# A change to a kernel

A Trainium2 kernel in Tile for eight cores. Each change is traced through the code before it is run; then its result is given, and at the end why.

## The inputs

From the reference program:

~~~python
kernel_name = 'mk_vit_tower_cls_d1_tok_img512_r4_693f46'
~~~

The reference program's inputs, by name, type and shape, before any split over the cores:

~~~text
x: bfloat16 [128, 64, 64, 128]
cls_tok: bfloat16 [1, 1, 128]
L0_tok_conv_w: bfloat16 [3, 3, 1, 128]
L0_tok_conv_b: bfloat16 [128]
L0_attn_W_proj: bfloat16 [128, 128, 4]
L0_attn_W_filt: bfloat16 [128, 128, 3]
L0_ffn_Wg: bfloat16 [128, 8]
L0_ffn_W1: bfloat16 [8, 128, 512]
L0_ffn_b1: bfloat16 [8, 512]
L0_ffn_W2: bfloat16 [8, 512, 128]
L0_ffn_b2: bfloat16 [8, 128]
L0_ffn_ln_g: bfloat16 [128]
L0_ffn_ln_b: bfloat16 [128]
L0_ffn_out_g: bfloat16 [128]
L0_ffn_out_b: bfloat16 [128]
~~~

## The kernel

This version passes the check below.

~~~python
import contextlib
import numpy as np
import concourse.bass as bass
from concourse import mybir
from concourse.libnrt import PhysicalAddress, logical_to_physical_core_id, get_dma_mask_from_physical
BF = mybir.dt.bfloat16
F32 = mybir.dt.float32
U32 = mybir.dt.uint32
ALU = mybir.AluOpType
ACTF = mybir.ActivationFunctionType
EPS = 1e-5
NPAIR = 8
BATCHES = [(0, 1), (2, 3), (4, 5), (6,), (7,)]
XPAIRS = 4
NCTX = 3
NFFN = 8
SHIFT = 0.25
def input_shard_spec():
    return {"x": (("core_a", "core_b", "hbm"), None, None, None)}
def _bf16(a):
    import ml_dtypes
    return np.ascontiguousarray(np.asarray(a, np.float64).astype(np.float32).astype(ml_dtypes.bfloat16))
def _constants():
    R = np.zeros((2, 64, 3, 2, 8))
    for i in range(2):
        for dy in range(3):
            for oy in range(8):
                lo, hi = 8 * oy - 1 + dy, 8 * oy + 6 + dy
                R[i, max(lo, 0):min(hi, 63) + 1, dy, i, oy] = 1.0 / 64
    R = R.reshape(128, 48)
    t = np.arange(64)[:, None]
    w = np.pi * (2 * np.arange(64)[None, :] + 1) / 128
    C, S = np.cos(t * w), np.sin(t * w)
    def blk(m):
        z = np.zeros((128, 128))
        z[:64, :64] = m
        z[64:, 64:] = m
        return z
    fwd = np.stack([blk(C - S), blk(C), blk(-S)], 1)
    inv = np.stack([blk((C - S).T), blk(-S.T), blk(-C.T)], 1) / 64
    half = 64
    tt = np.arange(65)[:, None]
    fr = 10000.0 ** (-np.arange(half) / half)
    phi = tt * fr[None, :]
    pe = np.concatenate([np.sin(phi), np.cos(phi)], 1)
    Gr, Gi = C.T @ pe[:64], -S.T @ pe[:64]
    dup = lambda g: np.concatenate([g, g], 0).T
    G = np.stack([dup(Gr), dup(Gi - Gr), dup(Gr + Gi),
                  np.concatenate([pe[1:], pe[1:]], 0).T,
                  np.repeat(pe[:1], 128, 0).T], 1)
    ident = np.eye(128)[:, None, :]
    cb = np.concatenate([R.reshape(128, 1, 48).reshape(128, 48), ident.reshape(128, 128),
                         fwd.reshape(128, 384), inv.reshape(128, 384)], 1)
    return _bf16(cb), np.ascontiguousarray(G.reshape(128, 640).astype(np.float32))
class Sched:
    CROSS, SAME = 0.2, 0.12
    def __init__(self):
        self.t = dict(PE=0.0, ACT=0.0, DVE=0.0, POOL=0.0, SP=0.0)
        self.written, self.read = {}, {}
        self.held = set()
        self.streams = []
        self.n = 0
    @staticmethod
    def names(aps):
        return [a if isinstance(a, str) else a.name for a in aps]
    def lag(self, ev, eng):
        t, e = ev
        if e != eng:
            return t + self.CROSS
        return t + (0.0 if e in ("PE", "SP") else self.SAME)
    def earliest(self, op):
        eng = op.eng
        s = self.t[eng]
        for n in op.ins:
            s = max(s, self.lag(self.written[n], eng) if n in self.written and n not in self.held else 1e9)
        for n in op.outs:
            if n in self.written:
                s = max(s, self.lag(self.written[n], eng))
            if n in self.read:
                s = max(s, self.lag(self.read[n], eng))
        return s
    def commit(self, op):
        s = self.earliest(op)
        e = s + op.dur
        print('PRED', op.eng, '%.3f %.3f' % (s, op.dur), op.outs[0] if op.outs else '-')
        self.t[op.eng] = e
        for n in op.ins:
            if e > self.read.get(n, (0, ""))[0]:
                self.read[n] = (e, op.eng)
        for n in op.outs:
            self.written[n] = (e, op.eng)
        op.fn()
    def add(self, gen, prio):
        self.streams.append([gen, prio if isinstance(prio, list) else [prio], None])
    def step(self, s, value=None):
        try:
            s[2] = s[0].send(value)
        except StopIteration:
            s[2] = None
            self.streams.remove(s)
    def issue(self, s):
        for op in s[2]:
            self.commit(op)
        self.step(s)
    def run(self):
        for s in list(self.streams):
            self.step(s)
        while self.streams:
            moved = True
            while moved:
                moved = False
                for s in list(self.streams):
                    r = s[2]
                    if isinstance(r, Queue) and r.items:
                        self.step(s, r.items.pop(0))
                        moved = True
            best = None
            for s in self.streams:
                r = s[2]
                if isinstance(r, Queue):
                    continue
                if isinstance(r, Alloc):
                    if not r.pool.free:
                        continue
                    est = self.t[r.eng]
                    for n in r.ins:
                        est = max(est, self.lag(self.written[n], r.eng) if n in self.written and n not in self.held else 1e9)
                    f = min(r.pool.free, key=self.free_at)
                    est = max(est, self.free_at(f) + self.CROSS)
                else:
                    est = self.earliest(r[0])
                if est > 1e8:
                    continue
                key = (round(est, 3), s[1][0])
                if best is None or key < best[0]:
                    best = (key, s)
            assert best is not None, [(type(s[2]).__name__, s[1][0]) for s in self.streams]
            s = best[1]
            r = s[2]
            if isinstance(r, Alloc):
                f = min(r.pool.free, key=self.free_at)
                r.pool.free.remove(f)
                self.step(s, f)
                assert isinstance(s[2], list)
            self.issue(s)
    def free_at(self, tile):
        n = tile[:].name
        return max(self.read.get(n, (0, ""))[0], self.written.get(n, (0, ""))[0])
class Queue:
    def __init__(self, items=()):
        self.items = list(items)
    def put(self, v):
        self.items.append(v)
class Pool:
    def __init__(self, tiles):
        self.free = list(tiles)
    def put(self, t):
        self.free.append(t)
class Alloc:
    def __init__(self, pool, eng, *ins):
        self.pool, self.eng, self.ins = pool, eng, Sched.names(ins)
class Op:
    def __init__(self, eng, dur, outs, ins, fn):
        self.eng, self.dur, self.fn = eng, dur, fn
        self.outs, self.ins = Sched.names(outs), Sched.names(ins)
def kernel(tc, ins, outs):
    nc = tc.nc
    out = outs[0]
    x = ins["x"]
    cb_np, G_np = _constants()
    cb_d = nc.inline_tensor(cb_np, name="const_bf")
    G_d = nc.inline_tensor(G_np, name="const_g")
    PE, ACT, DVE, POOL, SP = nc.tensor, nc.scalar, nc.vector, nc.gpsimd, nc.sync
    sched = Sched()
    def size(ap):
        n = 1
        for d in ap.shape[1:]:
            n *= d
        return n
    def mm(o, lhsT, rhs, start=True, stop=True, f32=False):
        return Op("PE", max(25, size(rhs) / 1.9 * (4 if f32 else 1)) / 1000, [o], [lhsT, rhs],
                  lambda: PE.matmul(o, lhsT=lhsT, rhs=rhs, start=start, stop=stop))
    def transpose(o, i, ident):
        return Op("PE", 0.07, [o], [i], lambda: PE.transpose(o, i, ident))
    def copy(o, i):
        return [Op("ACT", (51 + 0.833 * size(o)) / 1000, [o], [i], lambda: ACT.copy(out=o, in_=i))]
    def act(o, i, func, **kw):
        return [Op("ACT", (51 + 0.833 * size(o)) / 1000, [o], [i], lambda: ACT.activation(out=o, in_=i, func=func, **kw))]
    def aps(*a):
        return [v for v in a if v is not None and not isinstance(v, (int, float))]
    def dve(name, o, dur=None, reads=(), **kw):
        n = size(o)
        ptr = any(k.startswith("scalar") and v is not None and not isinstance(v, (int, float)) for k, v in kw.items())
        rd = [v for k, v in kw.items() if k in ("in0", "in1", "in_", "in_max", "in_values", "scalar", "scalar1", "scalar2")]
        return [Op("DVE", (65 + 60 * ptr + 1.04 * n) / 1000 if dur is None else dur, [o], aps(*rd), lambda: getattr(DVE, name)(out=o, **kw))]
    def pool(name, o, dur, **kw):
        rd = [v for k, v in kw.items() if k in ("in0", "in1", "in_", "scalar1", "scalar2")]
        return [Op("POOL", dur, [o], aps(*rd), lambda: getattr(POOL, name)(out=o, **kw))]
    with contextlib.ExitStack() as es:
        cpool = es.enter_context(tc.tile_pool(name="const", bufs=1))
        ppool = es.enter_context(tc.tile_pool(name="psum", bufs=1, space=bass.MemoryType.PSUM))
        counter = [0]
        def T(shape, dtype, name):
            return cpool.tile(shape, dtype, name=name)
        def make(n, shape, dtype, name, where=cpool):
            return Pool([where.tile(shape, dtype, name=f"{name}{i}") for i in range(n)])
        ps_s = make(2, [128, 512], F32, "pss", ppool)
        ps_m = make(2, [128, 512], F32, "psm", ppool)
        ps_h = make(2, [128, 512], F32, "psh", ppool)
        ps_o = make(2, [128, 512], F32, "pso", ppool)
        xt = [T([128, 16, 128], BF, f"x{i}") for i in range(4 * XPAIRS)]
        dma = [1.1]
        def moved(tile, nbytes):
            n = tile[:].name
            dma[0] = max(dma[0], sched.read.get(n, (0, ""))[0] + 1.5) + nbytes / 330e3
            sched.written[n] = (dma[0] + 1.6, "SP")
        def load_quarter(p, q):
            t = xt[4 * (p % XPAIRS) + q]
            SP.dma_start(out=t[:], in_=x[2 * p:2 * p + 2, :, 16 * q:16 * q + 16, :].rearrange("i y x c -> (i y) x c"))
            moved(t, 128 * 4096)
        cb = T([128, 944], BF, "cb")
        rows = T([9, 128], BF, "rows")
        rows2 = T([2, 128], BF, "rows2")
        convb = T([1, 128], BF, "convb")
        ACT.dma_start(out=rows[:], in_=ins["L0_tok_conv_w"].rearrange("a b o c -> (a b o) c"))
        ACT.dma_start(out=cb[:], in_=cb_d[:, :])
        moved(cb, 128 * 1888)
        ACT.dma_start(out=convb[:], in_=ins["L0_tok_conv_b"].rearrange("(o c) -> o c", o=1))
        ACT.dma_start(out=rows2[0:1, :], in_=ins["L0_ffn_ln_g"].rearrange("(o c) -> o c", o=1))
        ACT.dma_start(out=rows2[1:2, :], in_=ins["L0_ffn_ln_b"].rearrange("(o c) -> o c", o=1))
        for q in range(4):
            load_quarter(0, q)
        Rm = cb[:, 0:48]
        ident = cb[:, 48:176]
        fwd = [cb[:, 176 + 128 * k:176 + 128 * (k + 1)] for k in range(3)]
        inv = [cb[:, 560 + 128 * k:560 + 128 * (k + 1)] for k in range(3)]
        ACT.preload_act_table(ACTF.Gelu_apprx_tanh)
        mhalf = T([128, 4], F32, "mhalf")
        POOL.memset(mhalf[:], -0.5)
        S_pool = make(NCTX, [128, 15, 16, 8], BF, "S")
        for st in S_pool.free:
            POOL.memset(st[:, 9:15], 0.0)
        b1r = T([1, 8, 512], BF, "b1r")
        POOL.dma_start(out=b1r[:], in_=ins["L0_ffn_b1"].rearrange("(o e) h -> o e h", o=1))
        Wg = T([128, 8], BF, "Wg")
        POOL.dma_start(out=Wg[:], in_=ins["L0_ffn_Wg"][:, :])
        b2 = T([8, 128], BF, "b2")
        POOL.dma_start(out=b2[:], in_=ins["L0_ffn_b2"][:, :])
        og = T([128, 128], BF, "og")
        POOL.dma_start(out=og[:], in_=ins["L0_ffn_out_g"][:].partition_broadcast(128))
        ob = T([128, 128], BF, "ob")
        POOL.dma_start(out=ob[:], in_=ins["L0_ffn_out_b"][:].partition_broadcast(128))
        iota = T([128, 8], F32, "iota")
        POOL.iota(iota[:], pattern=[[1, 8]], base=0, channel_multiplier=0, allow_small_or_imprecise_dtypes=True)
        sched.t["POOL"] = 7.0
        sched.t["ACT"] = 4.0
        Wf = T([128, 384], BF, "Wf")
        SP.dma_start(out=Wf[:], in_=ins["L0_attn_W_filt"].rearrange("w v s -> w (v s)"))
        moved(Wf, 2 ** 17)
        Wp = T([128, 512], BF, "Wp")
        SP.dma_start(out=Wp[:], in_=ins["L0_attn_W_proj"].rearrange("w v s -> w (v s)"))
        moved(Wp, 2 ** 17)
        clsb = T([128, 128], BF, "clsb")
        SP.dma_start(out=clsb[:], in_=ins["cls_tok"][0, 0, :].partition_broadcast(128))
        moved(clsb, 2 ** 16)
        G = T([128, 5, 128], F32, "G")
        SP.dma_start(out=G[:], in_=G_d[:, :].rearrange("p (f k) -> p f k", f=5))
        moved(G, 128 * 2560)
        W1 = [T([128, 4, 512], BF, f"W1_{g}") for g in range(2)]
        W2 = [T([128, 4, 4, 128], BF, f"W2_{g}") for g in range(2)]
        for g in range(2):
            e0, e1 = 4 * g, 4 * g + 4
            SP.dma_start(out=W1[g][:], in_=ins["L0_ffn_W1"][e0:e1].rearrange("e c h -> c e h"))
            moved(W1[g], 2 ** 19)
        for q in range(4):
            load_quarter(1, q)
        for g in range(2):
            e0, e1 = 4 * g, 4 * g + 4
            SP.dma_start(out=W2[g][:].rearrange("p e k d -> p e (k d)"),
                         in_=ins["L0_ffn_W2"][e0:e1].rearrange("e (p k) d -> p e (k d)", k=4))
            moved(W2[g], 2 ** 19)
        for p in range(2, XPAIRS):
            for q in range(4):
                load_quarter(p, q)
        ones = T([1, 128], BF, "ones")
        DVE.memset(ones[:], 1.0)
        ones_s = T([1, 128], BF, "ones_s")
        DVE.memset(ones_s[:], 1.0 / (128 * SHIFT))
        bgm = T([128, 128], F32, "bgm")
        DVE.memset(bgm[:], 1.0 / 128)
        sched.t["DVE"] = 1.0
        for n, t in ((rows, 3.0), (convb, 7.0), (rows2, 9.0), (mhalf, 2.0), (iota, 7.0), (ones, 1.0), (ones_s, 1.0), (bgm, 1.0), (b1r, 9.0), (Wg, 9.0), (b2, 9.0), (og, 9.0), (ob, 9.0)):
            sched.written[n[:].name] = (t, "SP")
        cols = T([128, 9], F32, "cols")
        cols2 = T([128, 2], F32, "cols2")
        lng, lnb = cols2[:, 0:1], cols2[:, 1:2]
        wk15 = T([128, 5, 3], F32, "wk15")
        diag = [T([128, 9, 128], BF, "diag0"), T([128, 6, 128], BF, "diag1")]
        diag_g = T([128, 128], BF, "diag_g")
        identf = T([128, 128], F32, "identf")
        Ff = T([128, 3, 3, 128], F32, "Ff")
        Ft = T([128, 2, 3, 128], F32, "Ft")
        Wgh = T([128, 2, 8], BF, "Wgh")
        bg = T([128, 1], F32, "bg")
        bgb = T([128, 128], BF, "bgb")
        W1f = [T([128, 512], BF, f"W1f{e}") for e in range(8)]
        Wf32 = T([128, 3, 128], F32, "Wf32")
        Wg32 = T([128, 8], F32, "Wg32")
        Wgf = T([128, 8], F32, "Wgf")
        held = [diag[0][:].name, diag[1][:].name, Ff[:].name, Ft[:].name, Wgh[:].name]
        sched.held.update(held)
        def dg(k):
            return diag[0][:, k, :] if k < 9 else diag[1][:, k - 9, :]
        def setup_conv():
            tp = yield Alloc(ps_m, "PE", rows[:], cb[:])
            yield [mm(tp[:, 0:9], rows[:, :], ident[0:9, 0:9])]
            yield dve("tensor_copy", cols[:], in_=tp[:, 0:9])
            ps_m.put(tp)
            cw = cols[:, 0:9].rearrange("p (a b) -> p a b", b=3)
            yield dve("tensor_tensor", wk15[:, 1, :], in0=cw[:, :, 0], in1=cw[:, :, 1], op=ALU.add)
            yield dve("tensor_tensor", wk15[:, 2, :], in0=cw[:, :, 1], in1=cw[:, :, 2], op=ALU.add)
            yield dve("tensor_tensor", wk15[:, 0, :], in0=wk15[:, 1, :], in1=cw[:, :, 2], op=ALU.add)
            yield dve("tensor_copy", wk15[:, 3, :], in_=cw[:, :, 0])
            yield dve("tensor_copy", wk15[:, 4, :], in_=cw[:, :, 2])
            for k in range(15):
                yield dve("tensor_scalar", dg(k), dur=0.16, in0=ident, scalar1=wk15[:, k // 3, k % 3:k % 3 + 1], scalar2=None, op0=ALU.mult)
            sched.held -= set(held[0:2])
            tp = yield Alloc(ps_m, "PE", rows2[:], cb[:])
            yield [mm(tp[:, 0:2], rows2[:, :], ident[0:2, 0:2])]
            yield dve("tensor_copy", cols2[:], in_=tp[:, 0:2])
            ps_m.put(tp)
            yield dve("tensor_scalar", diag_g[:], dur=0.16, in0=ident, scalar1=lng, scalar2=None, op0=ALU.mult)
            yield dve("scalar_tensor_tensor", bg[:], in0=lnb, scalar=1.0 / SHIFT, in1=lng, op0=ALU.mult, op1=ALU.subtract)
            yield dve("tensor_scalar", bgm[:], in0=bgm[:], scalar1=bg[:], scalar2=None, op0=ALU.mult)
            yield dve("tensor_copy", bgb[:], in_=bgm[:])
            yield dve("tensor_copy", identf[:], in_=ident)
        def setup_filters():
            yield dve("tensor_copy", Wf32[:], in_=Wf[:].rearrange("w (v s) -> w s v", s=3))
            for f in (4, 3, 0, 1, 2):
                fp = yield Alloc(ps_m, "PE", G[:], Wf32[:])
                yield [mm(fp[:, 0:384], G[:, f, :], Wf32[:].rearrange("p s v -> p (s v)"), f32=True)]
                src = fp[:, 0:384].rearrange("p (s v) -> p s v", s=3)
                yield copy(Ff[:, :, f, :] if f < 3 else Ft[:, f - 3, :, :], src)
                ps_m.put(fp)
                if f == 3:
                    sched.held.discard(held[3])
            sched.held.discard(held[2])
        def fold_w1():
            for e in range(8):
                up = yield Alloc(ps_m, "PE", W1[e // 4][:], b1r[:], bgb[:])
                group = [mm(up[:], bgb[:], W1[e // 4][:, e % 4, :], True, False),
                         mm(up[:], ones_s[:], b1r[:, e, :], False, e % 2 == 0)]
                if e % 2:
                    group.append(mm(up[:], diag_g[:], W1[e // 4][:, e % 4, :], False, True))
                yield group
                dst = W1f[e][:].rearrange("c (k p) -> c k p", k=4)
                src = up[:].rearrange("c (p k) -> c k p", k=4)
                if e % 2:
                    yield copy(dst, src)
                else:
                    yield dve("scalar_tensor_tensor", dst, in0=W1[e // 4][:, e % 4, :].rearrange("c (p k) -> c k p", k=4),
                              scalar=lng, in1=src, op0=ALU.mult, op1=ALU.add)
                ps_m.put(up)
                if e == 0:
                    yield dve("tensor_copy", Wg32[:], in_=Wg[:])
                    gp = yield Alloc(ps_m, "PE", bgm[:], Wg32[:])
                    yield [mm(gp[:, 0:8], bgm[:], Wg32[:], f32=True)]
                    yield dve("scalar_tensor_tensor", Wgf[:], in0=Wg32[:], scalar=lng, in1=gp[:, 0:8], op0=ALU.mult, op1=ALU.add)
                    ps_m.put(gp)
                    yield dve("tensor_copy", Wgh[:, 0, :], in_=Wgf[:])
                    sched.held.discard(held[4])
                    yield dve("tensor_tensor", Wgh[:, 1, :], in0=Wgf[:], in1=Wgh[:, 0, :], op=ALU.subtract)
                    sched.held.discard(held[4])
        fin = [T([128, 128], BF, f"fin{p}") for p in range(NPAIR)]
        recv = T([128, NPAIR, 8, 128], BF, "recv")
        Ccls = [T([128, 128], BF, f"Ccls{i}") for i in range(3)]
        class Ctx:
            pass
        def front_ctx(i):
            c = Ctx()
            for n, sh, dt in (("h", [128, 128], F32), ("st", [128, 6], F32), ("mv", [128, 2], F32), ("ve", [128, 1], F32),
                              ("r", [128, 1], F32), ("x1", [128, 128], BF), ("x1T", [128, 128], BF), ("xs", [128, 4, 128], BF),
                              ("kf", [128, 3, 128], BF), ("yt", [128, 128], BF), ("yl", [128, 128], F32)):
                setattr(c, n, T(sh, dt, f"{n}_f{i}"))
            return c
        def ffn_ctx(i):
            c = Ctx()
            for n, sh, dt in (("h2", [128, 128], F32), ("st", [128, 6], F32), ("mv", [128, 2], F32), ("ve", [128, 2], F32),
                              ("r", [128, 2], F32), ("xh", [128, 128], BF), ("xl", [128, 128], F32), ("xnT", [128, 128], BF),
                              ("top", [128, 8], F32), ("idx", [128, 8], U32), ("d", [128, 2], F32), ("th", [128, 2], F32),
                              ("eq", [128, 2, 8], F32), ("g12", [128, 2], F32), ("ga", [128, 2, 8], F32), ("gt", [128, 8], F32),
                              ("gT", [8, 128], BF), ("acc", [128, 128], F32)):
                setattr(c, n, T(sh, dt, f"{n}_b{i}"))
            c.begun = Queue()
            return c
        def stats(c, src):
            yield dve("bn_stats", c.st[:], dur=0.2, in_=src)
            yield dve("bn_aggr", c.mv[:], in_=c.st[:])
        def rsqrt(c):
            yield dve("tensor_scalar", c.ve[:, 0:1], in0=c.mv[:, 1:2], scalar1=EPS, scalar2=None, op0=ALU.add)
            yield pool("tensor_tensor", c.r[:, 0:1], 0.5, in0=c.ve[:, 0:1], in1=mhalf[:, 0:1], op=ALU.pow)
        def project(c):
            yield from stats(c, c.h[:])
            yield from rsqrt(c)
            yield dve("tensor_scalar", c.x1[:], in0=c.h[:], scalar1=c.mv[:, 0:1], scalar2=c.r[:], op0=ALU.subtract, op1=ALU.mult)
            tp = yield Alloc(ps_m, "PE", c.x1[:])
            tb = tp[:].bitcast(BF)[:, 0:128]
            yield [transpose(tb, c.x1[:], ident)]
            yield copy(c.x1T[:], tb)
            ps_m.put(tp)
            pp = yield Alloc(ps_m, "PE", c.x1T[:])
            yield [mm(pp[:], c.x1T[:], Wp[:])]
            yield copy(c.xs[:], pp[:].rearrange("p (v s) -> p s v", s=4))
            ps_m.put(pp)
        def ffn_front(c):
            yield from stats(c, c.h2[:])
            yield dve("tensor_scalar", c.ve[:, 0:1], in0=c.mv[:, 1:2], scalar1=EPS, scalar2=None, op0=ALU.add)
            yield dve("tensor_scalar", c.ve[:, 1:2], in0=c.mv[:, 1:2], scalar1=1.0 + EPS, scalar2=EPS * EPS, op0=ALU.mult, op1=ALU.add)
            yield pool("tensor_tensor", c.r[:], 0.66, in0=c.ve[:], in1=mhalf[:, 0:2], op=ALU.pow)
            yield dve("tensor_scalar", c.xh[:], in0=c.h2[:], scalar1=c.mv[:, 0:1], scalar2=c.r[:, 1:2], op0=ALU.subtract, op1=ALU.mult)
            tp = yield Alloc(ps_m, "PE", c.xh[:])
            tb = tp[:].bitcast(BF)[:, 0:128]
            yield [transpose(tb, c.xh[:], ident)]
            yield act(c.xnT[:], tb, ACTF.Copy, bias=SHIFT)
            ps_m.put(tp)
            yield pool("tensor_scalar", c.xl[:], 0.76, in0=c.h2[:], scalar1=c.mv[:, 0:1], scalar2=c.r[:, 0:1], op0=ALU.subtract, op1=ALU.mult)
        def gates_of(c):
            lp = yield Alloc(ps_m, "PE", c.xnT[:], Wgh[:])
            yield [mm(lp[:, 0:8], c.xnT[:], Wgh[:, 0, :], True, False), mm(lp[:, 0:8], c.xnT[:], Wgh[:, 1, :], False, True)]
            yield dve("max", c.top[:], in_=lp[:, 0:8])
            yield dve("max_index", c.idx[:], in_max=c.top[:], in_values=lp[:, 0:8])
            ps_m.put(lp)
            yield dve("tensor_tensor", c.d[:, 0:1], in0=c.top[:, 0:1], in1=c.top[:, 1:2], op=ALU.subtract)
            yield dve("tensor_tensor", c.d[:, 1:2], in0=c.top[:, 1:2], in1=c.top[:, 0:1], op=ALU.subtract)
            yield act(c.th[:], c.d[:], ACTF.Tanh, scale=0.5)
            sh = [128, 2, 8]
            yield dve("tensor_tensor", c.eq[:], in0=c.idx[:, 0:2].unsqueeze(2).broadcast_to(sh), in1=iota[:].unsqueeze(1).broadcast_to(sh), op=ALU.is_equal)
            yield dve("tensor_scalar", c.g12[:], in0=c.th[:], scalar1=0.5, scalar2=0.5, op0=ALU.mult, op1=ALU.add)
            yield dve("tensor_tensor", c.ga[:], in0=c.eq[:], in1=c.g12[:].unsqueeze(2).broadcast_to(sh), op=ALU.mult)
            yield dve("tensor_tensor", c.gt[:], in0=c.ga[:, 0, :], in1=c.ga[:, 1, :], op=ALU.add)
            tp = yield Alloc(ps_m, "PE", c.gt[:], identf[:])
            yield [transpose(tp[0:8, 0:128], c.gt[:], identf[:])]
            yield copy(c.gT[:], tp[0:8, 0:128])
            ps_m.put(tp)
            bp = yield Alloc(ps_m, "PE", c.gT[:])
            yield [mm(bp[:, 0:128], c.gT[:], b2[:])]
            yield dve("tensor_tensor", c.acc[:], in0=bp[:, 0:128], in1=c.xl[:], op=ALU.add)
            ps_m.put(bp)
        def finish(c, dst):
            yield pool("tensor_tensor", c.h2[:], 0.38, in0=c.h2[:], in1=ob[:], op=ALU.add)
            yield from stats(c, c.acc[:])
            yield from rsqrt(c)
            yield dve("scalar_tensor_tensor", c.acc[:], in0=c.acc[:], scalar=c.mv[:, 0:1], in1=og[:], op0=ALU.subtract, op1=ALU.mult)
            yield dve("scalar_tensor_tensor", dst, in0=c.acc[:], scalar=c.r[:, 0:1], in1=c.h2[:], op0=ALU.mult, op1=ALU.add)
        q_sp, q_S, q_ffn, q_done, q_load = Queue(), Queue(), Queue(), Queue(), Queue()
        q_exp, q_hps, q_hT, q_o, q_fin = Queue(), Queue(), Queue(), Queue(), Queue()
        f_free, b_free = Queue([front_ctx(i) for i in range(NCTX)]), Queue([ffn_ctx(i) for i in range(NFFN)])
        hT_pool = make(4, [128, 4, 128], BF, "hT")
        def pooling():
            for p in range(NPAIR):
                for q in range(4):
                    t = xt[4 * (p % XPAIRS) + q]
                    sp = yield Alloc(ps_s, "PE", t[:], cb[:])
                    sv = sp[:, 0:288].rearrange("p (o s k) -> p o s k", o=2, s=9)
                    group = []
                    for o in range(2):
                        for xi in range(8):
                            seg = 1 if xi == 0 else (2 if xi == 7 else 0)
                            group.append(mm(sv[:, o, 3 * seg:3 * seg + 3, :].rearrange("p a b -> p (a b)"), t[:, 8 * o + xi, :], Rm,
                                            xi in (0, 1, 7), xi in (0, 6, 7)))
                    yield group
                    q_sp.put(sp)
                    if p + XPAIRS < NPAIR:
                        load_quarter(p + XPAIRS, q)
        def evacuate():
            for p in range(NPAIR):
                S = None
                for q in range(4):
                    sp = yield q_sp
                    sv = sp[:, 0:288].rearrange("p (o s k) -> p s o k", o=2, s=9)
                    if q == 0:
                        S = yield Alloc(S_pool, "ACT", sp[:])
                    yield copy(S[:, 0:9, :, 2 * q:2 * q + 2].rearrange("p s k o -> p s o k"), sv)
                    ps_s.put(sp)
                q_S.put((p, S))
        def front(prio):
            while True:
                c = yield f_free
                item = yield q_S
                if item is None:
                    q_S.put(None)
                    return
                p, S = item
                prio[0] = 1 + p / 10
                yield pool("tensor_copy", S[:, 9:12, :, 1:8], 0.4, in_=S[:, 6:9, :, 0:7])
                yield pool("tensor_copy", S[:, 12:15, :, 0:7], 0.4, in_=S[:, 3:6, :, 1:8])
                hp = yield Alloc(ps_m, "PE", S[:], diag[0][:], diag[1][:], convb[:])
                yield [mm(hp[:, 0:128], ones[:], convb[:], True, False)] + [
                    mm(hp[:, 0:128], S[:, k, :, :].rearrange("p a b -> p (a b)"), dg(k), False, k == 14) for k in range(15)]
                S_pool.put(S)
                yield copy(c.h[:], hp[:, 0:128])
                ps_m.put(hp)
                yield from project(c)
                y = c.xs[:, 0, :]
                b = yield b_free
                for i in range(3):
                    yf = yield Alloc(ps_m, "PE", y)
                    yield [mm(yf[:, 128 * f:128 * (f + 1)], fwd[f], y) for f in range(3)]
                    yield dve("tensor_tensor", c.kf[:], in0=yf[:, 0:384].rearrange("p (f v) -> p f v", f=3), in1=Ff[:, i, :, :], op=ALU.mult)
                    ps_m.put(yf)
                    zp = yield Alloc(ps_m, "PE", c.kf[:], Ccls[i][:])
                    yield [mm(zp[:, 0:128], ident, Ccls[i][:], True, False)] + [
                        mm(zp[:, 0:128], inv[f], c.kf[:, f, :], False, f == 2) for f in range(3)]
                    if i < 2:
                        yield dve("tensor_tensor", c.yt[:], in0=zp[:, 0:128], in1=c.xs[:, i + 1, :], op=ALU.mult)
                        y = c.yt[:]
                    else:
                        yield dve("tensor_tensor", c.yl[:], in0=zp[:, 0:128], in1=c.xs[:, 3, :], op=ALU.mult)
                    ps_m.put(zp)
                yield dve("tensor_tensor", b.h2[:], in0=c.yl[:], in1=c.h[:], op=ALU.add)
                f_free.put(c)
                yield from ffn_front(b)
                q_exp.put((p, b))
                yield from gates_of(b)
                b.begun.put(p)
                if p == NPAIR - 1:
                    q_S.put(None)
        def expert_up():
            for _ in range(NPAIR):
                p, b = yield q_exp
                for e in range(8):
                    hps = yield Alloc(ps_h, "PE", b.xnT[:], W1f[e][:])
                    yield [mm(hps[:, 128 * k:128 * (k + 1)], W1f[e][:, 128 * k:128 * (k + 1)], b.xnT[:]) for k in range(4)]
                    q_hps.put((p, b, e, hps))
        def expert_act():
            for _ in range(8 * NPAIR):
                p, b, e, hps = yield q_hps
                hT = yield Alloc(hT_pool, "ACT", hps[:])
                yield act(hT[:].rearrange("p k t -> p (k t)"), hps[:], ACTF.Gelu_apprx_tanh)
                ps_h.put(hps)
                q_hT.put((p, b, e, hT))
        def expert_down():
            for _ in range(8 * NPAIR):
                p, b, e, hT = yield q_hT
                o = yield Alloc(ps_o, "PE", hT[:], W2[e // 4][:])
                yield [mm(o[:, 0:128], hT[:, k, :], W2[e // 4][:, e % 4, k, :], k == 0, k == 3) for k in range(4)]
                hT_pool.put(hT)
                q_o.put((p, b, e, o))
        def expert_sum():
            for _ in range(8 * NPAIR):
                p, b, e, o = yield q_o
                if e == 0:
                    yield b.begun
                yield dve("scalar_tensor_tensor", b.acc[:], in0=o[:, 0:128], scalar=b.gt[:, e:e + 1], in1=b.acc[:], op0=ALU.mult, op1=ALU.add)
                ps_o.put(o)
                if e == 7:
                    q_fin.put((p, b))
        def finishing():
            for _ in range(NPAIR):
                p, b = yield q_fin
                yield from finish(b, fin[p][:])
                b_free.put(b)
                q_done.put(p)
        fin_cls = T([128, 128], BF, "fin_cls")
        cf, cbk = front_ctx("c"), ffn_ctx("c")
        zc = T([128, 128], F32, "zc")
        ycn = T([128, 128], F32, "ycn")
        hTc = T([128, 8, 4], F32, "hTc")
        hgc = T([128, 8, 4], BF, "hgc")
        ocol = T([128, 1], F32, "ocol")
        q_cls = Queue()
        def cls_front():
            yield dve("tensor_copy", cf.h[:], in_=clsb[:])
            yield from project(cf)
            yc = cf.xs[:, 0, :]
            for i in range(3):
                yield dve("tensor_tensor", Ccls[i][:], in0=Ft[:, 0, i, :], in1=yc, op=ALU.mult)
                yield dve("tensor_tensor", zc[:], in0=Ft[:, 1, i, :], in1=yc, op=ALU.mult)
                yield dve("tensor_tensor", ycn[:], in0=zc[:], in1=cf.xs[:, i + 1, :], op=ALU.mult)
                yc = ycn[:]
            yield dve("tensor_tensor", cbk.h2[:], in0=cf.h[:], in1=yc, op=ALU.add)
            q_cls.put(1)
        def cls_ffn():
            yield q_cls
            c = cbk
            yield from ffn_front(c)
            yield from gates_of(c)
            hps = yield Alloc(ps_h, "PE", *[w[:] for w in W1f])
            yield [mm(hps[:, 4 * e + k:4 * e + k + 1], W1f[e][:, 128 * k:128 * (k + 1)], c.xnT[:, 0:1]) for e in range(8) for k in range(4)]
            yield act(hTc[:].rearrange("p e k -> p (e k)"), hps[:, 0:32], ACTF.Gelu_apprx_tanh)
            ps_h.put(hps)
            yield dve("tensor_tensor", hgc[:], in0=hTc[:], in1=c.gt[:].unsqueeze(2).broadcast_to([128, 8, 4]), op=ALU.mult)
            op = yield Alloc(ps_o, "PE", hgc[:], W2[0][:], W2[1][:])
            hgf = hgc[:].rearrange("p e k -> p (e k)")
            yield [mm(op[:, 0:1], W2[ek // 16][:, ek // 4 % 4, ek % 4, :], hgf[:, ek:ek + 1], ek == 0, ek == 31) for ek in range(32)]
            yield copy(ocol[:], op[:, 0:1])
            ps_o.put(op)
            op = yield Alloc(ps_o, "PE", ocol[:])
            yield [mm(op[:, 0:128], ocol[:].broadcast_to([128, 128]), identf[:], f32=True)]
            yield dve("tensor_tensor", c.acc[:], in0=op[:, 0:128], in1=c.acc[:], op=ALU.add)
            ps_o.put(op)
            yield from finish(c, fin_cls[:])
            q_cls.put(2)
        nb = len(BATCHES)
        v_in = out[:, 1:65, :].rearrange("(r m) t c -> m t r c", r=8)
        POOLE, SPE = mybir.EngineType.Pool, mybir.EngineType.SP
        order = tc.manual_schedule(engines={mybir.EngineType.PE, mybir.EngineType.Activation, mybir.EngineType.DVE, POOLE})
        with order, tc.collective(replica_groups=[list(range(8))], shared_outs=[recv[:]], sems=nb) as cc:
            def exchange(b, stores):
                pairs = BATCHES[b]
                for arm in tc.SwitchCoreId([POOLE, SPE], n=128):
                    r = arm.logical % 8
                    root = logical_to_physical_core_id(arm.logical - r, arm.node_id_4)
                    pa = PhysicalAddress.from_phys(root, node_id=arm.node_id_4)
                    if r:
                        mask = get_dma_mask_from_physical(arm.pa.phys, root)
                        for p in pairs:
                            cc.remote_dma(recv[:, p, r, :], fin[p][:], remote_sem=cc.sems[b],
                                          pid=pa.pnc, routing_id=pa.rid, dma_engine_mask=mask)
                        continue
                    if b == 0:
                        cc.wait_entry_barrier(synchronizes=[recv[:]])
                    if b == 2:
                        SP.dma_start(out=out[:, 0, :], in_=fin_cls[:])
                    for p in pairs:
                        SP.dma_start(out=out[2 * p:2 * p + 2, 1:65, :], in_=fin[p][:])
                    for sb in stores:
                        total = 0
                        for s in range(1, 8):
                            src = logical_to_physical_core_id(arm.logical + s, arm.node_id_4)
                            total += bin(get_dma_mask_from_physical(src, root)).count("1") * len(BATCHES[sb])
                        cc.wait_inc(cc.sems[sb], total, acquire=[recv[:]])
                        for p in BATCHES[sb]:
                            for i in range(2):
                                SP.dma_start(out=v_in[2 * p + i, :, 1:8, :], in_=recv[64 * i:64 * (i + 1), p, 1:8, :])
            def sending():
                for b, pairs in enumerate(BATCHES):
                    for _ in pairs:
                        yield q_done
                    if b == 2:
                        yield q_cls
                    stores = ([b - 1] if b else []) + ([b] if b == nb - 1 else [])
                    yield [Op("POOL", 1.0, [], [fin[p][:] for p in pairs], lambda: exchange(b, stores))]
            sched.add(setup_conv(), 0)
            sched.add(setup_filters(), 4)
            sched.add(cls_front(), 3)
            sched.add(fold_w1(), 5)
            for i in range(NCTX):
                prio = [1]
                sched.add(front(prio), prio)
            sched.add(pooling(), 2)
            sched.add(evacuate(), 0)
            sched.add(expert_act(), 5)
            sched.add(expert_sum(), 6)
            sched.add(expert_down(), 7)
            sched.add(expert_up(), 8)
            sched.add(finishing(), 5)
            sched.add(sending(), 0)
            sched.add(cls_ffn(), 4)
            sched.run()
            print("PREDICTED", sched.t)
~~~

## The check

Each version is built for the chip and then run in the instruction-level simulator with its race detector on. The run must end, and the outputs must be finite and agree with the reference within bounds. A version can fail by a data race, a semaphore race, a deadlock, NaN or inf, wrong values, a read of memory that it has not written, or a refusal by the build. The simulator fills memory that was never written with NaN and refuses most reads of bytes that still belong to an earlier tile. Tile gives a tile its slot at its first write; tiles of one tag take their slots in the order in which the code first writes them, while other ready work may be reordered; a deadlock over slots is found when the kernel is built.

## Change 1, to the kernel above

~~~diff
--- before.py
+++ after.py
@@ -11,6 +11,7 @@
 EPS = 1e-5
 NPAIR = 8
 BATCHES = [(0, 1), (2, 3), (4, 5), (6,), (7,)]
+LOOK = 0.15
 XPAIRS = 4
 NCTX = 3
 NFFN = 8
@@ -20,6 +21,9 @@
 def _bf16(a):
     import ml_dtypes
     return np.ascontiguousarray(np.asarray(a, np.float64).astype(np.float32).astype(ml_dtypes.bfloat16))
+def _split(a):
+    hi = _bf16(a)
+    return np.ascontiguousarray(np.concatenate([hi, _bf16(a - np.asarray(hi, np.float64))], 1))
 def _constants():
     R = np.zeros((2, 64, 3, 2, 8))
     for i in range(2):
@@ -51,7 +55,7 @@
     ident = np.eye(128)[:, None, :]
     cb = np.concatenate([R.reshape(128, 1, 48).reshape(128, 48), ident.reshape(128, 128),
                          fwd.reshape(128, 384), inv.reshape(128, 384)], 1)
-    return _bf16(cb), np.ascontiguousarray(G.reshape(128, 640).astype(np.float32))
+    return _bf16(cb), _split(G.reshape(128, 640))
 class Sched:
     CROSS, SAME = 0.2, 0.12
     def __init__(self):
@@ -115,6 +119,7 @@
                         self.step(s, r.items.pop(0))
                         moved = True
             best = None
+            cands = []
             for s in self.streams:
                 r = s[2]
                 if isinstance(r, Queue):
@@ -132,17 +137,28 @@
                 if est > 1e8:
                     continue
                 key = (round(est, 3), s[1][0])
+                cands.append((key, s))
                 if best is None or key < best[0]:
                     best = (key, s)
             assert best is not None, [(type(s[2]).__name__, s[1][0]) for s in self.streams]
             s = best[1]
+            eng, lim = self.head(s[2])
+            for key, o in cands:
+                if key[1] < s[1][0] and key[0] < lim and self.head(o[2])[0] == eng and key[0] < best[0][0] + LOOK:
+                    if best[1] is s or key < best[0]:
+                        best = (key, o)
+            s = best[1]
             r = s[2]
             if isinstance(r, Alloc):
                 f = min(r.pool.free, key=self.free_at)
-                r.pool.free.remove(f)
+                r.pool.get(f)
                 self.step(s, f)
                 assert isinstance(s[2], list)
             self.issue(s)
+    def head(self, r):
+        if isinstance(r, Alloc):
+            return r.eng, self.t[r.eng] + 1.0
+        return r[0].eng, self.earliest(r[0]) + sum(o.dur for o in r)
     def free_at(self, tile):
         n = tile[:].name
         return max(self.read.get(n, (0, ""))[0], self.written.get(n, (0, ""))[0])
@@ -152,10 +168,17 @@
     def put(self, v):
         self.items.append(v)
 class Pool:
-    def __init__(self, tiles):
-        self.free = list(tiles)
+    def __init__(self, tiles, cap=1000):
+        self.tiles, self.cap = tiles, cap
+    @property
+    def free(self):
+        return self.tiles if self.cap else []
+    def get(self, t):
+        self.tiles.remove(t)
+        self.cap -= 1
     def put(self, t):
-        self.free.append(t)
+        self.tiles.append(t)
+        self.cap += 1
 class Alloc:
     def __init__(self, pool, eng, *ins):
         self.pool, self.eng, self.ins = pool, eng, Sched.names(ins)
@@ -194,7 +217,7 @@
         rd = [v for k, v in kw.items() if k in ("in0", "in1", "in_", "in_max", "in_values", "scalar", "scalar1", "scalar2")]
         return [Op("DVE", (65 + 60 * ptr + 1.04 * n) / 1000 if dur is None else dur, [o], aps(*rd), lambda: getattr(DVE, name)(out=o, **kw))]
     def pool(name, o, dur, **kw):
-        rd = [v for k, v in kw.items() if k in ("in0", "in1", "in_", "scalar1", "scalar2")]
+        rd = [v for k, v in kw.items() if k in ("in0", "in1", "in_", "scalar", "scalar1", "scalar2")]
         return [Op("POOL", dur, [o], aps(*rd), lambda: getattr(POOL, name)(out=o, **kw))]
     with contextlib.ExitStack() as es:
         cpool = es.enter_context(tc.tile_pool(name="const", bufs=1))
@@ -204,10 +227,8 @@
             return cpool.tile(shape, dtype, name=name)
         def make(n, shape, dtype, name, where=cpool):
             return Pool([where.tile(shape, dtype, name=f"{name}{i}") for i in range(n)])
-        ps_s = make(2, [128, 512], F32, "pss", ppool)
-        ps_m = make(2, [128, 512], F32, "psm", ppool)
-        ps_h = make(2, [128, 512], F32, "psh", ppool)
-        ps_o = make(2, [128, 512], F32, "pso", ppool)
+        banks = [ppool.tile([128, 512], F32, name=f"ps{i}") for i in range(8)]
+        ps_s, ps_m, ps_h, ps_o = Pool(banks, 2), Pool(banks, 4), Pool(banks, 3), Pool(banks, 2)
         xt = [T([128, 16, 128], BF, f"x{i}") for i in range(4 * XPAIRS)]
         dma = [1.1]
         def moved(tile, nbytes):
@@ -263,8 +284,8 @@
         clsb = T([128, 128], BF, "clsb")
         SP.dma_start(out=clsb[:], in_=ins["cls_tok"][0, 0, :].partition_broadcast(128))
         moved(clsb, 2 ** 16)
-        G = T([128, 5, 128], F32, "G")
-        SP.dma_start(out=G[:], in_=G_d[:, :].rearrange("p (f k) -> p f k", f=5))
+        G = T([128, 2, 5, 128], BF, "G")
+        SP.dma_start(out=G[:], in_=G_d[:, :].rearrange("p (a f k) -> p a f k", a=2, f=5))
         moved(G, 128 * 2560)
         W1 = [T([128, 4, 512], BF, f"W1_{g}") for g in range(2)]
         W2 = [T([128, 4, 4, 128], BF, f"W2_{g}") for g in range(2)]
@@ -304,7 +325,6 @@
         bg = T([128, 1], F32, "bg")
         bgb = T([128, 128], BF, "bgb")
         W1f = [T([128, 512], BF, f"W1f{e}") for e in range(8)]
-        Wf32 = T([128, 3, 128], F32, "Wf32")
         Wg32 = T([128, 8], F32, "Wg32")
         Wgf = T([128, 8], F32, "Wgf")
         held = [diag[0][:].name, diag[1][:].name, Ff[:].name, Ft[:].name, Wgh[:].name]
@@ -335,11 +355,10 @@
             yield dve("tensor_copy", bgb[:], in_=bgm[:])
             yield dve("tensor_copy", identf[:], in_=ident)
         def setup_filters():
-            yield dve("tensor_copy", Wf32[:], in_=Wf[:].rearrange("w (v s) -> w s v", s=3))
             for f in (4, 3, 0, 1, 2):
-                fp = yield Alloc(ps_m, "PE", G[:], Wf32[:])
-                yield [mm(fp[:, 0:384], G[:, f, :], Wf32[:].rearrange("p s v -> p (s v)"), f32=True)]
-                src = fp[:, 0:384].rearrange("p (s v) -> p s v", s=3)
+                fp = yield Alloc(ps_m, "PE", G[:], Wf[:])
+                yield [mm(fp[:, 0:384], G[:, a, f, :], Wf[:], a == 0, a == 1) for a in range(2)]
+                src = fp[:, 0:384].rearrange("p (v s) -> p s v", s=3)
                 yield copy(Ff[:, :, f, :] if f < 3 else Ft[:, f - 3, :, :], src)
                 ps_m.put(fp)
                 if f == 3:
@@ -397,7 +416,7 @@
             yield dve("bn_stats", c.st[:], dur=0.2, in_=src)
             yield dve("bn_aggr", c.mv[:], in_=c.st[:])
         def rsqrt(c):
-            yield dve("tensor_scalar", c.ve[:, 0:1], in0=c.mv[:, 1:2], scalar1=EPS, scalar2=None, op0=ALU.add)
+            yield pool("tensor_scalar", c.ve[:, 0:1], 0.1, in0=c.mv[:, 1:2], scalar1=EPS, scalar2=None, op0=ALU.add)
             yield pool("tensor_tensor", c.r[:, 0:1], 0.5, in0=c.ve[:, 0:1], in1=mhalf[:, 0:1], op=ALU.pow)
         def project(c):
             yield from stats(c, c.h[:])
@@ -414,8 +433,8 @@
             ps_m.put(pp)
         def ffn_front(c):
             yield from stats(c, c.h2[:])
-            yield dve("tensor_scalar", c.ve[:, 0:1], in0=c.mv[:, 1:2], scalar1=EPS, scalar2=None, op0=ALU.add)
-            yield dve("tensor_scalar", c.ve[:, 1:2], in0=c.mv[:, 1:2], scalar1=1.0 + EPS, scalar2=EPS * EPS, op0=ALU.mult, op1=ALU.add)
+            yield pool("tensor_scalar", c.ve[:, 0:1], 0.1, in0=c.mv[:, 1:2], scalar1=EPS, scalar2=None, op0=ALU.add)
+            yield pool("tensor_scalar", c.ve[:, 1:2], 0.1, in0=c.mv[:, 1:2], scalar1=1.0 + EPS, scalar2=EPS * EPS, op0=ALU.mult, op1=ALU.add)
             yield pool("tensor_tensor", c.r[:], 0.66, in0=c.ve[:], in1=mhalf[:, 0:2], op=ALU.pow)
             yield dve("tensor_scalar", c.xh[:], in0=c.h2[:], scalar1=c.mv[:, 0:1], scalar2=c.r[:, 1:2], op0=ALU.subtract, op1=ALU.mult)
             tp = yield Alloc(ps_m, "PE", c.xh[:])
@@ -430,14 +449,14 @@
             yield dve("max", c.top[:], in_=lp[:, 0:8])
             yield dve("max_index", c.idx[:], in_max=c.top[:], in_values=lp[:, 0:8])
             ps_m.put(lp)
-            yield dve("tensor_tensor", c.d[:, 0:1], in0=c.top[:, 0:1], in1=c.top[:, 1:2], op=ALU.subtract)
-            yield dve("tensor_tensor", c.d[:, 1:2], in0=c.top[:, 1:2], in1=c.top[:, 0:1], op=ALU.subtract)
+            yield pool("tensor_tensor", c.d[:, 0:1], 0.1, in0=c.top[:, 0:1], in1=c.top[:, 1:2], op=ALU.subtract)
+            yield pool("tensor_tensor", c.d[:, 1:2], 0.1, in0=c.top[:, 1:2], in1=c.top[:, 0:1], op=ALU.subtract)
             yield act(c.th[:], c.d[:], ACTF.Tanh, scale=0.5)
             sh = [128, 2, 8]
             yield dve("tensor_tensor", c.eq[:], in0=c.idx[:, 0:2].unsqueeze(2).broadcast_to(sh), in1=iota[:].unsqueeze(1).broadcast_to(sh), op=ALU.is_equal)
-            yield dve("tensor_scalar", c.g12[:], in0=c.th[:], scalar1=0.5, scalar2=0.5, op0=ALU.mult, op1=ALU.add)
-            yield dve("tensor_tensor", c.ga[:], in0=c.eq[:], in1=c.g12[:].unsqueeze(2).broadcast_to(sh), op=ALU.mult)
-            yield dve("tensor_tensor", c.gt[:], in0=c.ga[:, 0, :], in1=c.ga[:, 1, :], op=ALU.add)
+            yield pool("tensor_scalar", c.g12[:], 0.1, in0=c.th[:], scalar1=0.5, scalar2=0.5, op0=ALU.mult, op1=ALU.add)
+            yield pool("tensor_tensor", c.ga[:], 0.14, in0=c.eq[:], in1=c.g12[:].unsqueeze(2).broadcast_to(sh), op=ALU.mult)
+            yield pool("tensor_tensor", c.gt[:], 0.12, in0=c.ga[:, 0, :], in1=c.ga[:, 1, :], op=ALU.add)
             tp = yield Alloc(ps_m, "PE", c.gt[:], identf[:])
             yield [transpose(tp[0:8, 0:128], c.gt[:], identf[:])]
             yield copy(c.gT[:], tp[0:8, 0:128])
@@ -446,12 +465,13 @@
             yield [mm(bp[:, 0:128], c.gT[:], b2[:])]
             yield dve("tensor_tensor", c.acc[:], in0=bp[:, 0:128], in1=c.xl[:], op=ALU.add)
             ps_m.put(bp)
-        def finish(c, dst):
+        def finish(c, dst, late):
             yield pool("tensor_tensor", c.h2[:], 0.38, in0=c.h2[:], in1=ob[:], op=ALU.add)
             yield from stats(c, c.acc[:])
             yield from rsqrt(c)
-            yield dve("scalar_tensor_tensor", c.acc[:], in0=c.acc[:], scalar=c.mv[:, 0:1], in1=og[:], op0=ALU.subtract, op1=ALU.mult)
-            yield dve("scalar_tensor_tensor", dst, in0=c.acc[:], scalar=c.r[:, 0:1], in1=c.h2[:], op0=ALU.mult, op1=ALU.add)
+            eng = dve if late else (lambda name, o, **kw: pool(name, o, 0.76, **kw))
+            yield eng("scalar_tensor_tensor", c.acc[:], in0=c.acc[:], scalar=c.mv[:, 0:1], in1=og[:], op0=ALU.subtract, op1=ALU.mult)
+            yield eng("scalar_tensor_tensor", dst, in0=c.acc[:], scalar=c.r[:, 0:1], in1=c.h2[:], op0=ALU.mult, op1=ALU.add)
         q_sp, q_S, q_ffn, q_done, q_load = Queue(), Queue(), Queue(), Queue(), Queue()
         q_exp, q_hps, q_hT, q_o, q_fin = Queue(), Queue(), Queue(), Queue(), Queue()
         f_free, b_free = Queue([front_ctx(i) for i in range(NCTX)]), Queue([ffn_ctx(i) for i in range(NFFN)])
@@ -558,7 +578,7 @@
         def finishing():
             for _ in range(NPAIR):
                 p, b = yield q_fin
-                yield from finish(b, fin[p][:])
+                yield from finish(b, fin[p][:], p >= NPAIR - 2)
                 b_free.put(b)
                 q_done.put(p)
         fin_cls = T([128, 128], BF, "fin_cls")
@@ -599,7 +619,7 @@
             yield [mm(op[:, 0:128], ocol[:].broadcast_to([128, 128]), identf[:], f32=True)]
             yield dve("tensor_tensor", c.acc[:], in0=op[:, 0:128], in1=c.acc[:], op=ALU.add)
             ps_o.put(op)
-            yield from finish(c, fin_cls[:])
+            yield from finish(c, fin_cls[:], False)
             q_cls.put(2)
         nb = len(BATCHES)
         v_in = out[:, 1:65, :].rearrange("(r m) t c -> m t r c", r=8)
~~~

### Trace

1. Hunks in order.
 - `LOOK = 0.15` is new.
 - `_split` is new. `_constants` now returns G as bf16 high and low halves.
 - `Sched.run` collects `cands` and may swap its choice for a higher-priority stream. `head` is new, and `remove` becomes `r.pool.get(f)`.
 - `Pool` gains `cap`, and `free` becomes a property.
 - `pool()` lists `scalar` among its reads.
 - The four pairs of PSUM tiles become eight shared tiles `banks`, with caps 2, 4, 3, 2.
 - `G` becomes [128, 2, 5, 128] bf16, `Wf32` goes, and the filter product is two bf16 matmuls.
 - Small [P, n] ops (`ve`, `d`, `g12`, `ga`, `gt`) move from DVE to POOL.
 - `finish` takes `late`, which selects DVE or POOL for two `scalar_tensor_tensor`.

2. Shapes of G. `_split` concatenates two [128, 640] arrays on axis 1, giving [128, 1280] bf16. The view "p (a f k)" with a=2, f=5 gives k=128, equal to the tile. Bytes per partition are 2·5·128·2 = 2560, as before. Column a·640 + f·128 + k puts the high half at a=0 and the low half at a=1. The DMA has matching dtypes, so no cast arises on the SP queue.

3. Filter values. `mm(fp[:, 0:384], G[:, a, f, :], Wf[:], a == 0, a == 1)` starts with start=True and then accumulates over the same 384 columns. That is 1536 bytes, inside one bank. High plus low leaves about 2^-17 relative error in G, far under the bf16 roundings downstream. Is the layout still right? `Wf` columns are (v s), so fp columns are (v s), and `rearrange("p (v s) -> p s v", s=3)` yields [128, 3, 128], the shape of `Ff[:, :, f, :]`. The old code permuted Wf first and then read (s v): the same elements. No printed use of `Wf32` remains.

4. Pool sharing. `Pool(banks, 2)` and its siblings store the same list object, since the constructor no longer copies. A bank removed through `ps_m.get` therefore vanishes for `ps_h`, and `put` appends it for all. Each put goes to the pool that took the bank: tp, pp, hp, yf, zp, lp, bp, fp, up, gp to ps_m; sp to ps_s; hps to ps_h; o and op to ps_o. So no bank has two live users and the caps return to their values. `make` pools get cap 1000, and `for st in S_pool.free` still walks the list. Eight tiles of 2 KiB fill PSUM exactly.

5. Can the caps, 11 in sum over 8 banks, strand the Python scheduler at `assert best is not None`? List what each holder waits for.
 - ps_s waits for an S tile, which a front returns after its conv, and that needs ps_m.
 - ps_h waits for hT, which expert_down returns after taking ps_o.
 - ps_o may wait for `b.begun`, which follows `gates_of` and its ps_m allocations.
 - ps_m holders run to their put with no second allocation.

 The worst set without ps_m is 2 + 3 + 2 = 7 banks, which leaves one for ps_m. A ps_m holder always gives its bank back, so begun arrives, o is returned, hT drains and S returns.

6. One ps_m holder can wait: after yf, the multiply reads `Ff`, held until `setup_filters` ends. At most NCTX = 3 fronts can sit there, and the cap is 4. No expert pair has entered q_exp then, because every front needs Ff first. The banks in use are 3 + 2 of ps_s, perhaps 1 of cls, whose hps is released without any further allocation. Filters get a bank, so this closes.

7. The look-ahead. Each `cands` entry passed `est > 1e8`, so its inputs are written and a bank is free for an Alloc. Only stream heads are swapped, so each stream keeps its order. `head` receives Alloc or a nonempty list, never Queue. Comparing `key < best[0]` compares tuples of numbers. The emitted sequence remains one program order; `manual_schedule` follows it on the four engines, and Tile derives the semaphores from real accesses.

8. Ordering between streams rests on `written` and `held`. Suspicious lines: `sched.held.discard(held[4])` stands before the write of `Wgh[:, 1, :]`. Could a reordered lp matmul be emitted between the two writes and read bytes not yet written? It needs some xnT already written. DMA model: cb ends at 2.2, pair 0 at 8.6, G at 10.6, W1_0 at 12.2, visible at 13.8. Fold e=0: matmuls to about 14.5, the 512-wide DVE op to about 15.4, gp and Wgf to about 16.0, Wgh[0] near 16.2. The cls stream gets Ft near 13, runs nine multiplies to about 15.6, then stats, three POOL ops, xh, transpose and copy, so xnT near 19. Fronts wait for all of Ff and three filter rounds, so later still. The subtract is ready 0.12 after the first write, and look-ahead delays it only by short DVE ops. The margin is about 2 µs by a hand estimate, with contention pushing both.

9. POOL operands. `c.mv`, `c.top`, `c.th`, `c.eq`, `c.g12`, `c.ga` and `c.acc` are SBUF tiles. The Trainium skill's PSUM page bars GpSimd from PSUM, and the ops that read lp, bp or o (`max`, `max_index`, the acc adds) stay on DVE. POOL already ran tensor_scalar with two [P,1] pointers (`xl`), and a mixed F32 with BF add (`ob`). `scalar_tensor_tensor` on POOL is new, with an F32 pointer scalar, bf16 `og` and bf16 output `fin`. The Trainium skill does not say whether that engine takes it, and no printed rule refuses it.

10. Consecutive POOL ops: ve[0], ve[1], then pow reads both. The skill's GPSIMD page warns that Pool instructions are not a barrier between Q7 cores. Here each op reads and writes the same partitions, hence the same core's share, and Tile orders the accesses besides. `gt` goes from POOL to the PE transpose and the DVE scalar across engines, through Tile semaphores.

11. `finish`: the lambda passes name, o and 0.76 to `pool`, whose new `scalar` entry makes the model see `c.mv` and `c.r`. p = 0..5 use POOL, p = 6, 7 DVE, cls POOL. `b_free.put(b)` and `q_done.put(p)` come after the last emission, so `fin[p]` is written before `exchange`. The cls path likewise puts 2 after `fin_cls`; value 1 was taken early by cls_ffn, which was already waiting.

12. POOL carries the exchange arms too. The root waits on other cores' sends; those sends wait on other cores at most through the collective's entry barrier. POOL compute behind a root wait is only delayed, and no peer depends on it. The semaphore totals are untouched.

13. Weighing: no fault was followed to an end. What remains is POOL's acceptance of `scalar_tensor_tensor`, and the Wgh window. The riskiest new access is the bank sharing, closed by `self.tiles.remove(t)` on the one common list plus the 7-of-8 count in step 5. The forecast is a pass.

Verdict before the run: it passes the check (chance of passing: 84 in 100).

### Result

The version was refused by the build.

~~~text
ValueError: I-1179: Engine Pool is invalid for TensorScalarPtr instruction. Must be DVE. A scalar_tensor_tensor runs only on the Vector engine (DVE), and the compiler refuses the program. Use nc.vector.scalar_tensor_tensor
~~~

## Trying a fix

Steps 9 and 13 named it: POOL's acceptance of `scalar_tensor_tensor`. I-1179 refuses engine Pool for exactly that call, which `finish` makes through `eng` when `late` is false. POOL needs the arithmetic as `tensor_scalar` and `tensor_tensor`; that keeps it off DVE. No other printed `pool(...)` call uses the refused name.

~~~diff
--- before.py
+++ after.py
@@ -470,7 +470,11 @@
             yield from stats(c, c.acc[:])
             yield from rsqrt(c)
-            eng = dve if late else (lambda name, o, **kw: pool(name, o, 0.76, **kw))
-            yield eng("scalar_tensor_tensor", c.acc[:], in0=c.acc[:], scalar=c.mv[:, 0:1], in1=og[:], op0=ALU.subtract, op1=ALU.mult)
-            yield eng("scalar_tensor_tensor", dst, in0=c.acc[:], scalar=c.r[:, 0:1], in1=c.h2[:], op0=ALU.mult, op1=ALU.add)
+            if late:
+                yield dve("scalar_tensor_tensor", c.acc[:], in0=c.acc[:], scalar=c.mv[:, 0:1], in1=og[:], op0=ALU.subtract, op1=ALU.mult)
+                yield dve("scalar_tensor_tensor", dst, in0=c.acc[:], scalar=c.r[:, 0:1], in1=c.h2[:], op0=ALU.mult, op1=ALU.add)
+            else:
+                yield pool("tensor_scalar", c.acc[:], 0.76, in0=c.acc[:], scalar1=c.mv[:, 0:1], scalar2=c.r[:, 0:1], op0=ALU.subtract, op1=ALU.mult)
+                yield pool("tensor_tensor", c.acc[:], 0.38, in0=c.acc[:], in1=og[:], op=ALU.mult)
+                yield pool("tensor_tensor", dst, 0.38, in0=c.acc[:], in1=c.h2[:], op=ALU.add)
         q_sp, q_S, q_ffn, q_done, q_load = Queue(), Queue(), Queue(), Queue(), Queue()
         q_exp, q_hps, q_hT, q_o, q_fin = Queue(), Queue(), Queue(), Queue(), Queue()
~~~

The `tensor_scalar` has the form of the `xl` op, which passed on POOL, and the two `tensor_tensor` ops resemble the `ob` add. The factors `r` and `og` only change order, in F32, before the bf16 write of `dst`. No tile is added. The build stopped before any simulation, so the shared banks, the Wgh window and the new emission order remain untested; steps 5 to 8 support them, and a pass is likely. Chance of passing: 85 in 100.

The patched version passed the check.

The pass confirms that the build accepts the three Pool instructions and that the outputs stay in bounds; the patched version was not run on a chip. The patch cures the fault for the check and adds no order beyond the data's own. It gives up the fused form: each early `finish` and the cls one now issue three Pool instructions for two. The shared banks and the look-ahead passed with it, not tested alone.

## Why change 1 failed

The rule comes from the message: a `scalar_tensor_tensor` runs only on DVE. The new `eng` sends it to Pool whenever `late` is false, for pairs 0 to 5 and for cls: seven calls, 14 instructions. Before the change `finish` issued the same two lines through `dve`, and that protected them.

On a chip. The build refuses this version, so no program exists and nothing reaches a chip.

The trace in hindsight. Step 9 reached the right lines and then let the new pairing of engine and instruction pass because "no printed rule refuses it". Step 13 kept that pairing as an open doubt, yet called the bank sharing the riskiest new access and forecast a pass. The printed code gave a warning short of proof: before the change every `scalar_tensor_tensor` went through `dve`, while `pool` carried only `tensor_tensor`, `tensor_scalar` and `tensor_copy`. Step 11 placed the Pool calls correctly without asking whether they were legal.

Step 12 is false in placing Pool compute "behind a root wait". `cc.wait_inc` as called here executes nothing and holds no engine; only the root's later accesses to `recv`, the SP stores, and the end of the kernel wait for the count.

Step 8's window, `sched.held.discard(held[4])` before the write of `Wgh[:, 1, :]`, also stands in the kernel before the change and in the patched version, and both passed. Its 2 µs margin is an estimate that no run measured.

To carry over. When a change moves an instruction to another engine through a helper that looks it up by name, check that this engine accepts that instruction. Legal operands and other instructions already running there do not show it, and `scalar_tensor_tensor` is for DVE only.
